# A change to a kernel

A Trainium2 kernel in Tile. Each change is traced through the code before it is run; then its result is given, and at the end why.

## The inputs

The reference program's inputs, by name, type and shape:

~~~text
x: float32 [8, 256, 512]
fside_S2_0: float32 [256]
ctx_2048: float32 [8, 256, 512]
mask_BxSx4224_bf0: bool [8, 256, 1056]
L0_attn_Wq: float32 [512, 512]
L0_attn_Wk: float32 [128, 512]
L0_attn_Wv: float32 [128, 512]
L0_attn_Wo: float32 [512, 512]
L0_attn_lambda_q1: float32 [16]
L0_attn_lambda_k1: float32 [16]
L0_attn_lambda_q2: float32 [16]
L0_attn_lambda_k2: float32 [16]
L0_attn_ln_w: float32 [32]
L0_xattn_k: float32 [32, 512]
L0_ffn_gate_up_proj: float32 [8, 704, 512]
L0_ffn_down_proj: float32 [8, 512, 352]
L0_ffn_router_w: float32 [8, 512]
L1_attn_w_qkv: float32 [1536, 512]
L1_attn_w_o: float32 [512, 512]
L1_xattn_wq: float32 [512, 512]
L1_xattn_wk: float32 [512, 512]
L1_xattn_wv: float32 [512, 512]
L1_xattn_wo: float32 [512, 512]
L1_ffn_W_gate: float32 [16, 512]
L1_ffn_W_qkv: float32 [1536, 512]
~~~

## The kernel

This version passes the check below. Parts that the changes do not touch are left out, as marked.

~~~python
import math
from contextlib import ExitStack
import concourse.bass as bass
import concourse.tile as tile
from concourse import mybir
from concourse._compat import with_exitstack
from concourse.masks import make_identity
F32 = mybir.dt.float32
BF16 = mybir.dt.bfloat16
AF = mybir.ActivationFunctionType
ALU = mybir.AluOpType
AX = mybir.AxisListType
PSUM = bass.MemoryType.PSUM
P = 128
B, S, D = 8, 256, 512
NT = B * S // P
TPG = 4
NG = NT // TPG
GT = TPG * P
KB = D // P
EPS = 1e-5
FAR = 1.0e30
# ... lines 23 to 30 left out
NB = 2 * B * S // P + E - 1
# ... lines 32 to 36 left out
def decoder_kernel(ctx: ExitStack, tc: tile.TileContext, a: dict, out: bass.AP):
# ... lines 38 to 42 left out
    small = ctx.enter_context(tc.tile_pool(name="small", bufs=4))
    def x_tiles(pool):
        return [pool.tile([P, D], F32, tag=f"x{t}", name=f"x{t}") for t in range(NT)]
    rt = ctx.enter_context(tc.tile_pool(name="m_rt", bufs=1))
# ... lines 47 to 93 left out
    def load_w(slot, at, src, cols, behind=None):
        view = slot[:, at : at + KB * cols].rearrange("p (k c) -> p k c", k=KB)
        ins = nc.sync.dma_start(out=view, in_=src.rearrange("(k p) c -> p k c", p=P))
        if behind:
            wait_for(ins.ins, behind, "not among the tokens' transfers")
        return view
    def rsqrt(dst, src, scale):
        n = dst.shape[-1]
        nc.gpsimd.tensor_scalar(dst, src, scale, EPS, ALU.mult, ALU.add)
        nc.gpsimd.tensor_tensor(dst, dst, neg_half[:, :n], ALU.pow)
    def moments(mv, src):
        st = small.tile([P, 6], F32, tag="bn_st", name="bn_st")
        nc.vector.bn_stats(out=st, in_=src)
        nc.vector.bn_aggr(out=mv, in_=st)
    def norm_later(dst, src, later=lambda f: f()):
        mv = small.tile([P, 2], F32, tag="bn_mv", name="bn_mv")
        moments(mv, src)
        rstd = small.tile([P, 1], F32, tag="rstd", name="rstd")
        later(lambda: rsqrt(rstd, mv[:, 1:2], 1.0))
        return lambda: nc.vector.tensor_scalar(
            dst, src, mv[:, 0:1], rstd, ALU.subtract, ALU.mult
        )
    def layernorm(dst, src):
        norm_later(dst, src)()
    def transpose(psum, dst, src, tag="tr"):
        pt = psum.tile([P, KB, P], F32, tag=tag, name="pt")
        for k in range(KB):
            nc.tensor.transpose(pt[:, k, :], src[:, k * P : (k + 1) * P], ident)
        evacuate(dst, pt)
    def project(ps, lhsT, rhs, n=KB):
        for k in range(n):
            nc.tensor.matmul(ps, lhsT=lhsT(k), rhs=rhs(k), start=(k == 0), stop=(k == n - 1))
    MM, TR = 0.86, 0.45
    def product_steps(tile, lhsT, rhs, done):
        ps = []
        def step(k):
            if k == 0:
                ps.append(tile())
            nc.tensor.matmul(
                ps[0], lhsT=lhsT(k), rhs=rhs(k), start=(k == 0), stop=(k == KB - 1)
            )
            if k == KB - 1:
                done(ps[0])
        return [(MM, lambda k=k: step(k)) for k in range(KB)]
    def turned(pools, dst, src, tag="mm"):
        pt = pools.tile([P, KB, P], F32, tag=tag, name="pt")
        for k in range(KB):
            nc.tensor.transpose(pt[:, k, :], src[:, k * P : (k + 1) * P], ident)
        nc.scalar.copy(dst, pt)
    def turned_group(work, pools, g):
        xT = []
        def step(ti):
            if ti == 0:
                xT.append(work.tile([P, KB, GT], F32, tag="xT", name="xT", bufs=1))
# ... lines 148 to 154 stand in the diff
        def __init__(self):
            self.steps = []
        def push(self, *stages):
            self.steps.append(list(stages))
            for step in reversed(self.steps):
                step.pop(0)()
            self.steps = [step for step in self.steps if step]
        def flush(self):
            while self.steps:
                for step in reversed(self.steps):
                    step.pop(0)()
                self.steps = [step for step in self.steps if step]
    def diff_attention():
# ... lines 168 to 175 stand in the diff
            nc.sync.dma_start(
                out=wo[32 * t : 32 * t + 32],
                in_=a["L0_attn_Wo"][P * t : P * (t + 1), :].rearrange("(k d) c -> d k c", d=32),
            )
        lnw = const.tile([P, 1], F32, tag="lnw", name="lnw")
        for i in range(4):
            nc.sync.dma_start(out=lnw[32 * i : 32 * (i + 1), :], in_=a["L0_attn_ln_w"].unsqueeze(1))
        lv = const.tile([P, 4, HD0], F32, tag="lv", name="lv")
        for i, n in enumerate(("q1", "k1", "q2", "k2")):
            nc.sync.dma_start(
                out=lv[:, i, :],
                in_=a[f"L0_attn_lambda_{n}"].unsqueeze(0).broadcast_to([P, HD0]),
            )
        load_x(range(TPG, NT))
        spread_filters()
        wq = w[:, 5120:7168].rearrange("p (k c) -> p k c", k=KB)
        for i in range(KB):
            dst = wq[:, :, i * P : (i + 1) * P].rearrange("p k (n d) -> p k n d", d=HD0)
            src = wq_in.rearrange("p k (n i d) -> p k i n d", i=4, d=HD0)[:, :, i]
            for k in range(KB):
                if i % 2:
                    nc.vector.tensor_copy(dst[:, k], src[:, k])
                else:
                    nc.gpsimd.tensor_copy(dst[:, k], src[:, k])
        half = const.tile([P, 2], F32, tag="half", name="half")
        for i in range(2):
            nc.vector.tensor_reduce(
                half[:, i : i + 1],
                ident.rearrange("p (s i d) -> p s i d", i=2, d=HD0)[:, :, i, :],
                AX.XY,
                ALU.add,
            )
        quad = const.tile([P, 4], F32, tag="quad", name="quad")
        nc.vector.tensor_reduce(quad, ident.rearrange("p (t d) -> p t d", t=4), AX.X, ALU.add)
        nc.vector.tensor_scalar(
            wo, wo, lnw, 1.0 - LAMBDA_INIT, ALU.mult, ALU.mult
        )
        lam = const.tile([P, 4], F32, tag="lam", name="lam")
        lp = const.tile([P, 2, HD0], F32, tag="lp", name="lp")
        for i in range(2):
            nc.vector.tensor_tensor(lp[:, i, :], lv[:, 2 * i, :], lv[:, 2 * i + 1, :], ALU.mult)
        nc.vector.tensor_reduce(lam[:, 0:2], lp, AX.X, ALU.add)
        nc.scalar.activation(lam[:, 0:2], lam[:, 0:2], AF.Exp)
        nc.vector.tensor_tensor(lam[:, 2:3], lam[:, 1:2], lam[:, 0:1], ALU.subtract)
        nlam = const.tile([P, 1], F32, tag="nlam", name="nlam")
        nc.vector.tensor_scalar(nlam, lam[:, 2:3], LAMBDA_INIT, None, ALU.subtract)
        clear_slots(wpool)
        def prepare(work, pools, g, at, here):
            qT = work.tile([P, KB, GT], F32, tag="qT", name="qT")
            kz = work.tile([P, 2, GT], F32, tag="kz", name="kz")
            v = work.tile([P, TPG, P], F32, tag="v", name="v", bufs=3)
            xT, need = turned_group(work, pools, g)
            def values(ti, ps=[]):
                if ti == 0:
                    ps.append(pools.tile([P, TPG, P], F32, tag="mm", name="ps_v"))
                project(
                    ps[-1][:, ti, :],
                    lambda k: xT[0][:, k, ti * P : (ti + 1) * P],
                    lambda k: wv[:, k, :],
                )
                if ti == TPG - 1:
                    nc.scalar.copy(v, ps.pop())
            values_steps = [(MM, lambda ti=ti: values(ti)) for ti in range(TPG)]
            if g:
                need.append((0, values_steps))
            def keys(ps):
                for i in range(2):
                    nc.scalar.mul(kz[:, i, :], ps, half[:, i : i + 1])
            need.append(
                (
                    0,
                    product_steps(
                        lambda: pools.tile([P, GT], F32, tag="mm", name="ps_k"),
                        lambda k: wk[:, k, :],
                        lambda k: xT[0][:, k, :],
                        keys,
                    ),
                )
            )
            for c, first in enumerate((0, 1, 4, 5)):
                need.append((first, feature_block(pools, qT, xT, wq, 0, c, HD0**-0.5)))
            if g == 0:
                need.append((9, values_steps))
            if g == NG - 1:
# ... lines 260 to 267 stand in the diff
                lambda rows, c, at, n: kz[rows, c // 2 % 2, at : at + n],
                lambda k, h: v[:, k, 32 * (h % 4) : 32 * (h % 4) + 32],
            )
        cx = {}
        def load_context(work, t):
            cx[t] = work.tile([P, D], F32, tag="cx", name="cx")
            nc.sync.dma_start(out=cx[t], in_=cin[:, t, :])
        def turn_context(work, pools, t):
            c = work.tile([P, KB, P], F32, tag="cT", name="cT")
            turned(pools, c, cx.pop(t))
            nc.sync.dma_start(out=ctx_d[:, :, t * P : (t + 1) * P], in_=c)
            if t + 2 < NT:
                load_context(work, t + 2)
        def gather(work, pools, at, yT, n, c, o, r):
            k = c // 2 % 2 * 2 + c // 4
            y = yT[:, k, :]
            if c % 2 == 0:
                nc.vector.tensor_tensor(y, o, r, ALU.mult)
                return
            d = work.tile([P, S], F32, tag="second", name="second")
            nc.vector.scalar_tensor_tensor(d, o, nlam, r, ALU.mult, ALU.mult)
            nc.gpsimd.tensor_tensor(y, y, d, ALU.add)
            if n < B - 1:
                return
            sq = squares(n)[:, k, :]
            def sums():
                ps = pools.tile([P, 2, 4], F32, tag="mm", name="ps_ss")
                for i in range(2):
                    nc.tensor.matmul(
                        ps[:, i, :], lhsT=sq[:, i * P : (i + 1) * P], rhs=quad, start=True, stop=True
                    )
                rr = small.tile([P, 2 * 4], F32, tag="rr", name="rr")
                nc.vector.tensor_scalar(
                    rr, ps.rearrange("p i t -> p (i t)"), 1.0 / 32, EPS, ALU.mult, ALU.add
                )
                wide = work.tile([P, 2 * 4, 32], F32, tag="wide2", name="wide2")
                at(0, "end", lambda: nc.gpsimd.tensor_tensor(rr, rr, neg_half[:, :8], ALU.pow))
                at(1, "mid", lambda: nc.scalar.copy(wide, rr.unsqueeze(2).broadcast_to([P, 8, 32])))
                at(1, "fill", [(TR / 2, lambda: scale(wide))])
            def scale(wide):
                pt = pools.tile([P, 2, P], F32, tag="mm", name="pt_rr")
                for i in range(2):
                    nc.tensor.transpose(
                        pt[:, i, :], wide[:, 4 * i : 4 * i + 4, :].rearrange("p t d -> p (t d)"), ident
                    )
                nc.vector.tensor_tensor(y, y, pt.rearrange("p i q -> p (i q)"), ALU.mult)
                if k == 1:
                    last.extend(out_tile(work, pools, 2 * n + i, yT, at) for i in range(2))
                    for steps in last:
                        at(0, "fill", steps[: KB - 1])
                elif k == KB - 1:
                    for steps in last:
                        at(0, "fill", steps[KB - 1 :])
            at(1, "mid", lambda: nc.scalar.activation(sq, y, AF.Square))
            at(1, "fill", [(0.4, sums)])
        last = []
        def squares(n):
            n = n % 2 * KB * S
            return w[:, n : n + KB * S].rearrange("p (k s) -> p k s", k=KB)
        def out_tile(work, pools, t, yT, at):
            return out_block(pools, yT, t % 2, wo, lambda ps: add_norm_later(work, t, ps, at))
        def finish(work, pools, t0, yT, at):
            cost = 2 * (0.4 + TR + KB * MM)
            if t0 == NT - 2:
                return cost
            apart = 1 if t0 == NT - 4 else 2
            wide = {}
            sq = squares(t0 // 2)
            def norms(i):
                ps = pools.tile([P, H0], F32, tag="mm", name="ps_ss")
                for k in range(KB):
                    nc.tensor.matmul(
                        ps[:, 4 * k : 4 * k + 4], lhsT=sq[:, k, i * P : (i + 1) * P], rhs=quad, start=True, stop=True
                    )
                rr = small.tile([P, H0], F32, tag="rr", name="rr")
                nc.vector.tensor_scalar(rr, ps, 1.0 / 32, EPS, ALU.mult, ALU.add)
                def widen():
                    wide[i] = work.tile([P, H0, 32], F32, tag="wide", name="wide")
                    nc.scalar.copy(wide[i], rr.unsqueeze(2).broadcast_to([P, H0, 32]))
                def root(half):
                    r = rr[:, 8 * half : 8 * half + 8]
                    nc.gpsimd.tensor_tensor(r, r, neg_half[:, :8], ALU.pow)
                for half in range(2):
                    at(half * (apart - 1), "end", lambda half=half: root(half))
                at(apart, "end", widen)
                at(apart + 1, "fill", [(TR, lambda: scaled(i))])
            def scaled(i):
                pt = pools.tile([P, KB, P], F32, tag="mm", name="pt_rr")
                for k in range(KB):
                    nc.tensor.transpose(
                        pt[:, k, :],
                        wide[i][:, 4 * k : 4 * k + 4, :].rearrange("p t d -> p (t d)"),
                        ident,
                    )
                y = yT[:, :, i * P : (i + 1) * P]
                nc.vector.tensor_tensor(y, y, pt, ALU.mult)
# ... lines 364 to 370 stand in the diff
    def long_conv(router, load_experts, xh, ch, ps_t, meanwhile):
        skip = a["fside_S2_0"]
        with ExitStack() as st:
            work = st.enter_context(
                tc.tile_pool(name="c_work", bufs=2, side="right", reuse_waits="tile")
            )
            psum = st.enter_context(tc.tile_pool(name="c_ps", bufs=6, space=PSUM))
            sk = work.tile([P, S], F32, tag="skip", name="skip", bufs=1)
            nc.sync.dma_start(out=sk, in_=skip.unsqueeze(0).broadcast_to([P, S]))
            tokens = ctx_d.rearrange("p k (b i s) -> p k b i s", b=B, i=2)
            for i in range(2):
                for k in range(KB):
                    nc.sync.dma_start(out=ch[i][:, k], in_=tokens[:, k, :, i, :])
            def turn(t):
                transpose(ps_t, xh[t % 2][:, :, t // 2, :], x[t])
            for t in range(0, NT, 2):
                turn(t)
            route = router(work)
            shape = [P, B, NHEAD, NHEAD]
            for h in range(NH):
                i, at = divmod(h * NHEAD, P)
                hs = slice(at, at + NHEAD)
                xv, cv = xh[i], ch[i]
                wt = work.tile([P, D], F32, tag="wt", name="wt", bufs=3)
                nc.sync.dma_start(out=wt, in_=toeplitz(h))
                if h == 2:
                    load_experts()
                kv = work.tile([P, KB, B, NHEAD, NHEAD], F32, tag="kv", name="kv")
                for k in range(KB):
                    (nc.gpsimd if k == KB - 1 else nc.vector).tensor_tensor(
                        kv[:, k],
                        xv[:, k, :, hs].unsqueeze(2).broadcast_to(shape),
                        cv[:, k, :, hs].unsqueeze(3).broadcast_to(shape),
                        ALU.mult,
                    )
                u = work.tile([P, KB, B, NHEAD], F32, tag="u", name="u")
                nc.gpsimd.tensor_tensor(u, xv[:, :, :, hs], cv[:, :, :, hs], ALU.mult)
                nc.gpsimd.tensor_tensor(
                    u,
                    u,
                    sk[:, h * NHEAD : (h + 1) * NHEAD].unsqueeze(1).unsqueeze(1).broadcast_to([P, KB, B, NHEAD]),
                    ALU.mult,
                )
                us = work.tile([P, KB, B], F32, tag="us", name="us")
                nc.vector.tensor_reduce(us, u, AX.X, ALU.add)
                r = work.tile([P, KB, B, NHEAD], F32, tag="r", name="r")
                nc.gpsimd.tensor_tensor(
                    r,
                    cv[:, :, :, hs],
                    us.unsqueeze(3).broadcast_to([P, KB, B, NHEAD]),
# ... lines 421 to 455 left out
        at = pool.tile([P, m], F32, tag="fm_at", name="fm_at")
# ... lines 457 to 483 left out
    def experts(rt):
# ... lines 485 to 495 left out
        def load_gu_last(pieces):
            k = KB - 1
            gu[k] = [p[:, : E * FF].rearrange("p (e c) -> p e c", c=FF) for p in pieces]
# ... lines 499 to 507 left out
        before = rt.tile([P, P], F32, tag="before", name="before")
# ... lines 509 to 512 left out
        slots = rt.tile([P, 2, NT], mybir.dt.int32, tag="slots", name="slots")
# ... lines 514 to 528 left out
        def router(work, rows_late):
# ... lines 530 to 533 left out
            nc.gpsimd.affine_select(
# ... lines 535 to 537 left out
                fill=0.0,
# ... lines 539 to 551 left out
            def route(ps_t, xv, half):
# ... lines 553 to 573 left out
                def token_tile(i):
# ... lines 575 to 582 left out
                    xn.append(r)
# ... lines 584 to 613 left out
                def send():
# ... lines 615 to 621 left out
                    for j, oj in enumerate((o1, o2)):
# ... lines 623 to 625 left out
                        nc.vector.tensor_copy(slots[:, j, half:NT:2], sj)
                    why = "every token has its own slots"
                    for i, t in enumerate(tiles):
                        for j in range(2):
                            ins = nc.gpsimd.indirect_dma_start(
                                out=xs[:, :],
                                out_offset=bass.IndirectOffsetOnAxis(
                                    ap=slots[:, j, t : t + 1], axis=0
# ... lines 634 to 640 left out
                            if half == 0:
                                sent.append(ins.ins.name)
# ... lines 643 to 654 left out
        def block_table(ps_t, counts, half):
# ... lines 656 to 660 left out
            full = rt.tile([P, NT], F32, tag="full", name="full")
            blk = rt.tile([P, NB], F32, tag="blk", name="blk")
            for row, step in ((full, P), (blk, 1)):
                nc.gpsimd.iota(
                    row,
                    pattern=[[step, row.shape[-1]]],
# ... lines 667 to 705 left out
            row = rt.tile([P, NB], F32, tag="row", name="row_b")[:, :count]
            nc.vector.tensor_reduce(row, c, AX.X, ALU.max)
            nc.vector.tensor_tensor(row, blk, row, ALU.subtract)
# ... lines 709 to 716 left out
            else:
# ... lines 718 to 730 left out
                nc.vector.tensor_tensor(row, row, more, ALU.add)
            nc.vector.tensor_scalar(row, row, float(NT), float(P), ALU.min, ALU.mult)
            nc.vector.scalar_tensor_tensor(row, ex, float(ROWS), row, ALU.mult, ALU.add)
            for name, src in (("ex", ex), ("row", row)):
# ... lines 735 to 737 left out
        def blocks(ps_t, buffers, late_tokens, meanwhile):
            with ExitStack() as st:
# ... lines 740 to 744 left out
                def load(b):
# ... lines 746 to 754 left out
                    row = nc.values_load(
                        tables["row", half][0:1, n : n + 1],
# ... lines 757 to 762 left out
                    ins = nc.sync.dma_start(out=to, in_=xs[bass.ds(row, P), :])
                    if half == 0:
                        tc.declare_no_dep(
                            ins.ins,
                            group="dispatch1",
                            reason="all slots of these blocks are of tokens of the first half",
# ... lines 769 to 771 left out
                    xb[b] = e, row, to
# ... lines 773 to 775 left out
                for i, (f0, m) in enumerate(FCH):
# ... lines 777 to 781 left out
                    dn.append(d)
# ... lines 783 to 789 left out
                def gate_up(b):
                    e, row, _ = xb.pop(b)
                    x_b = xT.pop(b)
# ... lines 793 to 804 left out
                    behind.append((b, e, row, h))
                def down(then=lambda: None):
                    b, e, row, h = behind.pop(0)
# ... lines 808 to 817 left out
                    for i, (_, m) in enumerate(FCH):
# ... lines 819 to 830 left out
                    return nc.sync.dma_start(out=ys[bass.ds(row, P), :], in_=y).ins.name
# ... lines 832 to 890 left out
        def combine(t, buffers):
# ... lines 892 to 894 left out
            def load():
                nc.sync.dma_start(out=x[t], in_=xd[t])
                for j in range(2):
                    nc.gpsimd.indirect_dma_start(
                        out=y[j],
                        out_offset=None,
                        in_=ys[:, :],
                        in_offset=bass.IndirectOffsetOnAxis(ap=slots[:, j, t : t + 1], axis=0),
                    )
            def add(later=lambda f: f()):
                for j in range(2):
                    nc.vector.scalar_tensor_tensor(
                        x[t], y[j], v12[:, j, t : t + 1], x[t], ALU.mult, ALU.add
                    )
                norm.append(norm_later(x[t], x[t], later))
            return load, add, lambda: norm[0]()
        return clear_slots, load_experts, load_gu_last, router, blocks, combine, wide
    def causal_attention(name, prepare, finish, upb=KB, gather=None):
        engines = {
            mybir.EngineType.PE,
            mybir.EngineType.DVE,
            mybir.EngineType.Activation,
            mybir.EngineType.Pool,
        }
        with ExitStack() as st:
            work = st.enter_context(tc.tile_pool(name=f"{name}_work", bufs=2))
            ps_sc = st.enter_context(tc.tile_pool(name=f"{name}_sc", bufs=1, space=PSUM))
            ps_pv = st.enter_context(tc.tile_pool(name=f"{name}_pv", bufs=1, space=PSUM))
            pools = st.enter_context(tc.tile_pool(name=f"{name}_ps", bufs=3, space=PSUM))
            st.enter_context(tc.manual_schedule(engines=engines))
            neg, terms = [], []
            for i in range(2):
                neg.append(work.tile([P, 3, 4, upb], F32, tag=f"neg{i}", name="neg", bufs=1))
                n = work.tile([P, 2, 4, 32], BF16, tag=f"terms{i}", name="terms", bufs=1)
                nc.vector.memset(n, 0.0)
                terms.append(n)
            take = work.tile([P, upb], BF16, tag="take", name="take", bufs=1)
            with nc.allow_low_precision("zeros and ones"):
                nc.vector.tensor_reduce(
                    take, pick[:, : 3 * upb].rearrange("p (t c) -> p c t", t=3), AX.X, ALU.add
                )
            groups, negT, pT, yT = {}, {}, {}, {}
            def unit(u):
                return u // upb // 2, u // upb % 2, u % upb
            def maxima(u):
                g, b, c = unit(u)
                q, k, _ = groups[g]
                ps = ps_sc.tile([P, 4, D], F32, tag="sc", name="ps_q")
                block = ps[:, :, : 3 * P].rearrange("p s (j k) -> p s j k", j=3)
                for j, (i, keys) in enumerate(((0, 0), (1, 1), (1, 0))):
                    for s in range(4):
                        rows = slice(32 * s, 32 * s + 32)
                        nc.tensor.matmul(
                            block[:, s, j, :],
                            lhsT=q(rows, c, b * S + i * P, P),
                            rhs=k(rows, c, b * S + keys * P, P),
# ... lines 951 to 957 stand in the diff
                    out=rows,
                    in_=rows,
                    compare_op=ALU.is_ge,
                    fill=-FAR,
                    base=0,
                    pattern=[[0, 8], [-1, P]],
                    channel_multiplier=1,
                )
                return lambda: nc.vector.tensor_reduce(
                    neg[u // upb % 2][:, :, :, c], d, AX.X, ALU.max, negate=True
                )
            def split(n):
                rest = neg[n % 2]
                nc.vector.tensor_tensor(rest[:, 1], rest[:, 1], rest[:, 2], ALU.min)
                rest = rest[:, 0:2]
                for i in range(3):
                    t = terms[n % 2][:, :, :, i * upb : (i + 1) * upb]
                    nc.vector.tensor_copy(t, rest)
                    if i < 2:
                        less = work.tile([P, 2, 4, upb], F32, tag="less", name="less")
                        nc.vector.tensor_tensor(less, rest, t, ALU.subtract)
                        rest = less
            def turn(n):
                ps = pools.tile([P, 2, P], F32, tag="mm", name="ps_n")
                for i in range(2):
                    for s in range(4):
                        nc.tensor.matmul(
                            ps[32 * s : 32 * s + 32, i, :],
                            lhsT=terms[n % 2][:, i, s, :],
                            rhs=ident_b,
                            start=True,
                            stop=True,
                        )
                negT[n] = work.tile([P, S], BF16, tag="negT", name="negT")
                nc.scalar.copy(negT[n], ps.rearrange("p i c -> p (i c)"))
            def weights(u):
                g, b, c = unit(u)
                q, k, _ = groups[g]
                ps = ps_sc.tile([P, 4, D], F32, tag="sc", name="ps_k")
                block = ps[:, :, : 3 * P].rearrange("p s (j q) -> p s j q", j=3)
                for j in range(2):
                    at = 1 if j else slice(0, 3, 2)
                    for s in range(4):
                        rows = slice(32 * s, 32 * s + 32)
                        nc.tensor.matmul(
                            block[:, s, at, :],
                            lhsT=k(rows, c, b * S + j * P, P),
                            rhs=q(rows, c, b * S + j * P, P * (2 - j)),
                            start=True,
                            stop=False,
                        )
                    for s in range(4):
                        rows = slice(32 * s, 32 * s + 32)
                        nc.tensor.matmul(
                            block[:, s, at, :],
                            lhsT=take[rows, c : c + 1].broadcast_to([32, P]),
                            rhs=negT[u // upb][rows, j * P :],
# ... lines 1015 to 1019 left out
                nc.gpsimd.affine_select(
# ... lines 1021 to 1023 left out
                    fill=0.0,
# ... lines 1025 to 1028 left out
                if u < units - upb:
                    nc.gpsimd.tensor_tensor(p[:, 3], p[:, 1], p[:, 2], ALU.add)
            def products(u):
                g, b, c = unit(u)
                v = groups[g][2]
                p = pT.pop(u)
                late = u >= units - upb
# ... lines 1036 to 1048 left out
                first = p[:, 0:3:2] if late else p[:, 0:4:3]
                for j in range(2 if late else 1):
                    for s in range(4):
                        nc.tensor.matmul(
                            ps[32 * s : 32 * s + 32, 1, j * P :],
                            lhsT=ones_v,
                            rhs=p[:, 1, s, :] if j else first[:, :, s, :],
                            start=(j == 0),
                            stop=(j == 1 or not late),
                        )
                r = work.tile([P, S], F32, tag="rsum", name="rsum")
                nc.vector.reciprocal(r, ps[:, 1, :])
                if c == 0:
                    yT[u // upb] = work.tile([P, KB, S], F32, tag="yT", name="yT_b")
                if gather:
                    gather(work, pools, at, yT[u // upb], u // upb, c, ps[:, 0, :], r)
                else:
                    nc.vector.tensor_tensor(yT[u // upb][:, c, :], ps[:, 0, :], r, ALU.mult)
            upg = 2 * upb
            units = upg * NG
            wait = upb + 1
            lag = wait + 1
            now = [0]
            events = {}
            queue, after, current = [], [], []
            due = [0]
            def at(slots, place, f):
                if place == "fill":
                    after.append((now[0] + slots, f))
                    after.sort(key=lambda piece: piece[0])
                else:
                    events.setdefault((now[0] + slots, place), []).append(f)
            def happen(place):
                for f in events.pop((now[0], place), []):
                    f()
            def fill(budget):
                while budget > 0.3:
                    if not current:
                        if after and after[0][0] <= now[0]:
                            due[0] = units + 99
                            current.extend(after.pop(0)[1])
                        elif queue:
                            due[0], steps = queue.pop(0)
                            current.extend(steps)
                        else:
                            return 0.0
                    c, f = current.pop(0)
                    f()
                    budget -= c
                return budget
            def begin(g):
# ... lines 1100 to 1113 stand in the diff
                    products(u - lag)
# ... lines 1115 to 1133 stand in the diff
                    sums(u)
                    happen("mid")
# ... lines 1136 to 1146 stand in the diff
                        split(u // upb)
# ... lines 1148 to 1158 stand in the diff
                happen("start")
                happen("mid")
                fill(9.0)
                happen("end")
    def feature_block(pools, r, xT, w, at, c, scale=1.0):
        cs = slice(at + c * P, at + (c + 1) * P)
        return product_steps(
            lambda: pools.tile([P, GT], F32, tag="mm", name="ps_f"),
            lambda k: w[:, k, cs],
            lambda k: xT[0][:, k, :],
            lambda ps: nc.scalar.mul(r[:, c, :], ps, scale),
        )
    def token_block(pools, xT, w, at, ti, done):
        return product_steps(
            lambda: pools.tile([P, D], F32, tag="mm", name="ps_t"),
            lambda k: xT[0][:, k, ti * P : (ti + 1) * P],
            lambda k: w[:, k, at : at + D],
            done,
        )
    def out_block(pools, yT, i, w, done):
        return product_steps(
            lambda: pools.tile([P, D], F32, tag="mm", name="ps_o"),
            lambda k: yT[:, k, i * P : (i + 1) * P],
            lambda k: w[:, k, :],
            done,
        )
    def self_weights(w, behind):
        return load_w(w, 0, a["L1_attn_w_qkv"], 3 * D, behind), load_w(
            w, 3 * D * KB, a["L1_attn_w_o"], D, behind
        )
    def self_attention(wqkv, wo, arrive):
        for steps in zip(*[arrive(t) for t in range(TPG)]):
            for f in steps:
                f()
        def prepare(work, pools, g, at, here):
            qT = work.tile([P, KB, GT], F32, tag="qT", name="qT")
            kT = work.tile([P, KB, GT], F32, tag="kT", name="kT")
            v = work.tile([P, TPG, D], F32, tag="v", name="v_s")
            xT, need = turned_group(work, pools, g)
            for c in range(KB):
                need.append((c, feature_block(pools, qT, xT, wqkv, 0, c, HD1**-0.5)))
                need.append((c, feature_block(pools, kT, xT, wqkv, D, c)))
            if g + 1 < NG:
                for ti in range(TPG):
                    load, add, norm = arrive((g + 1) * TPG + ti)
                    first = max(0, 2 * KB * g - 1 + ti)
                    at(first - here, "end", load)
                    at(first - here + 1, "mid", lambda add=add: add(lambda f: at(0, "end", f)))
                    at(first - here + 2, "mid", norm)
            for ti in range(TPG):
                need.append(
# ... lines 1210 to 1217 left out
            return (
                need,
                lambda rows, c, at, n: qT[rows, c, at : at + n],
                lambda rows, c, at, n: kT[rows, c, at : at + n],
                lambda k, h: v[:, k, 32 * h : 32 * h + 32],
            )
        def finish(work, pools, t0, yT, at):
            for i in range(2):
                done = lambda ps, t=t0 + i: add_norm_later(work, t, ps, at)
                at(1, "fill", out_block(pools, yT, i, wo, done))
            return 2 * KB * MM
        causal_attention("s", prepare, finish)
    def cross_weights(w):
        return [
            load_w(w, i * D * KB, a[f"L1_xattn_{n}"], D)
            for i, n in enumerate(("wq", "wk", "wv", "wo"))
# ... lines 1234 to 1236 left out
    def seven_weights(work, w, eng):
        (a11, a12), (a21, a22) = quadrants(w)
        sums = [work.tile([P, 2, S], F32, tag="ws", name="ws", bufs=9) for _ in range(3)]
        eng.tensor_tensor(sums[0], a21, a22, ALU.add)
        eng.tensor_tensor(sums[1], sums[0], a11, ALU.subtract)
        eng.tensor_tensor(sums[2], a12, sums[1], ALU.subtract)
        eng.tensor_tensor(a21, a11, a21, ALU.subtract)
        return a11, a12, sums[1], a21, a22, sums[0], sums[2]
# ... lines 1245 to 1252 left out
    def seven_products(work, pools, weights, tokens, dst, token_major=False):
        def product(n):
            ps = pools.tile([P, 2, S], F32, tag="mm", name="ps_7")
            rows, cols = (tokens, weights) if token_major else (weights, tokens)
            for i in range(2):
                project(
                    ps[:, i, :],
                    lambda k: rows[n][:, k, i * P : (i + 1) * P],
# ... lines 1261 to 1277 left out
    def cross_attention(wq, wk, wv, wo):
        scale = D**-0.5
        def batch(work, pools, ps_s, n, qT, kT, v, cx, ctxT):
            q0 = n % 2 * S
            sc, sm = [], []
            def scores():
                for i in range(2):
# ... lines 1285 to 1291 left out
                    sc.append(work.tile([P, 2 * S], F32, tag="sc", name="sc_x"))
                    sm.append(small.tile([P, 1], F32, tag="xsm", name="xsm"))
                    nc.scalar.activation(sc[i], ps, AF.Exp, bias=mx, scale=scale, accum_out=sm[i])
                    nc.vector.reciprocal(sm[i], sm[i])
            def products():
# ... lines 1297 to 1299 left out
                yT.append(work.tile([P, KB, S], F32, tag="yT", name="yT_x", bufs=1))
                for f in range(0, KB, 2):
                    po = pools.tile([P, 2, S], F32, tag="pv", name="po_x", bufs=2)
# ... lines 1303 to 1310 left out
            def out():
                for i in range(2):
# ... lines 1313 to 1317 left out
                    r = work.tile([P, D], F32, tag="row", name="res")
# ... lines 1319 to 1322 left out
        with ExitStack() as st:
# ... lines 1324 to 1327 left out
            wk7 = seven_weights(work, wk, nc.gpsimd)
            wv7 = seven_weights(work, wv, nc.gpsimd)
            pipe = Pipeline()
            for g in range(NG):
                ctxs = []
                for n in range(2 * g, 2 * g + 2):
                    cx = work.tile([P, 2, D], F32, tag="cx", name="cx_x")
# ... lines 1335 to 1337 left out
                    ctxs.append((cx, ctxT))
# ... lines 1339 to 1355 left out
    def routed_weights(w):
        return load_w(w, 0, a["L1_ffn_W_qkv"], 3 * D), load_w(
            w, 3 * D * KB, a["L1_ffn_W_gate"], H1
        )
    def routed_attention(wqkv, wg):
        idx = index_row(const, H1, "idx_h")
        def prepare(work, pools, g, at, here):
# ... lines 1363 to 1393 left out
            def key(ti, ps):
# ... lines 1395 to 1404 left out
            xT, need = turned_group(work, pools, g)
            need.append((0, [(0.8, gates)]))
            need.append((0, feature_block(pools, qT, xT, wqkv, 0, 0, HD1**-0.5)))
            for ti in range(TPG):
                need.append(
                    (0, token_block(pools, xT, wqkv, D, ti, lambda ps, ti=ti: key(ti, ps)))
                )
            for c in range(1, 3):
                need.append((0, feature_block(pools, qT, xT, wqkv, 0, c, HD1**-0.5)))
            need.append((0, [(TR, keys_turned)]))
            for c in range(3, KB):
                need.append((c, feature_block(pools, qT, xT, wqkv, 0, c, HD1**-0.5)))
            for ti in range(TPG):
                need.append(
# ... lines 1419 to 1426 left out
            return (
                need,
                lambda rows, c, at, n: qT[rows, c, at : at + n],
                lambda rows, c, at, n: kT[rows, at : at + n],
                lambda k, h: v[:, k, :],
            )
        def finish(work, pools, t0, yT, at):
            def out(i):
# ... lines 1435 to 1439 left out
                at(1, "mid", lambda: nc.sync.dma_start(out=xout[:, t, :], in_=x[t]))
            for i in range(2):
                at(1, "fill", [(TR, lambda i=i: out(i))])
            return 2 * TR
# ... lines 1444 to 1507 left out
_TRANSPOSED = [
    "L0_attn_Wq",
    "L0_attn_Wk",
# ... lines 1511 to 1544 left out
~~~

## The check

Each version is built for the chip and then run in the instruction-level simulator with its race detector on. The run must end, and the outputs must be finite and agree with the reference within bounds. A version can fail by a data race, a semaphore race, a deadlock, NaN or inf, wrong values, a read of memory that it has not written, or a refusal by the build. The simulator fills memory that was never written with NaN and refuses most reads of bytes that still belong to an earlier tile. Tile gives a tile its slot at its first write; tiles of one tag take their slots in the order in which the code first writes them, while other ready work may be reordered; a deadlock over slots is found when the kernel is built.

## Change 1, to the kernel above

~~~diff
--- before.py
+++ after.py
@@ -148,7 +148,7 @@
             turned(pools, xT[0][:, :, ti * P : (ti + 1) * P], x[g * TPG + ti])
         return xT, [(0, [(TR, lambda ti=ti: step(ti))]) for ti in range(TPG)]
     def add_norm_later(work, t, ps, at):
-        r = work.tile([P, D], F32, tag="row", name="res", bufs=3)
+        r = work.tile([P, D], F32, tag="row", name="res")
         nc.vector.tensor_tensor(r, ps, x[t], ALU.add)
         at(1, "mid", norm_later(x[t], r, lambda f: at(0, "end", f)))
     class Pipeline:
@@ -168,8 +168,8 @@
         st0 = ctx.enter_context(ExitStack())
         wpool = st0.enter_context(tc.tile_pool(name="w_diff", bufs=1))
         w = wpool.tile([P, 7168], F32, tag="w", name="w_l0")
+        wk = load_w(w, 2048, a["L0_attn_Wk"], P)
         wq_in = load_w(w, 0, a["L0_attn_Wq"], D)
-        wk = load_w(w, 2048, a["L0_attn_Wk"], P)
         wv = load_w(w, 2560, a["L0_attn_Wv"], P)
         wo = w[:, 3072:5120].rearrange("p (k c) -> p k c", k=KB)
         for t in range(4):
@@ -260,8 +260,8 @@
                 for t in range(2):
                     load_context(work, t)
                 for t in range(NT):
-                    need.append((6 + t, [(TR, lambda t=t: turn_context(work, pools, t))]))
-                need.sort(key=lambda piece: piece[0])
+                    slot = 16 * g + 6 + t
+                    at(slot - here, "fill", [(TR, lambda t=t: turn_context(work, pools, t))])
             return (
                 need,
                 lambda rows, c, at, n: qT[rows, c // 4 * 2 + c % 2, at : at + n],
@@ -364,7 +364,7 @@
                 at(1, "fill", out_tile(work, pools, t0 + i, yT, at))
             at(1, "start", lambda: nc.scalar.activation(sq, yT, AF.Square))
             for i in range(2):
-                at(1 + apart * i, "fill", [(0.4, lambda i=i: norms(i))])
+                at(apart * (1 + i), "fill", [(0.4, lambda i=i: norms(i))])
             return cost
         causal_attention("a", prepare, finish, 8, gather)
         st0.close()
@@ -951,7 +951,7 @@
                             start=True,
                             stop=True,
                         )
-                d = work.tile([P, 3, 4, P], F32, tag="rows", name="rows", bufs=2 if gather else 1)
+                d = work.tile([P, 3, 4, P], F32, tag="rows", name="rows", bufs=2)
                 nc.scalar.copy(d.rearrange("p j s k -> p s j k"), block)
                 rows = d[:, 0:2].rearrange("p j s k -> p (j s) k")
                 nc.gpsimd.affine_select(
@@ -1100,14 +1100,24 @@
                 pieces, *groups[g] = prepare(work, pools, g, at, now[0])
                 queue.extend((upg * g + slot, steps) for slot, steps in pieces)
                 assert queue == sorted(queue, key=lambda piece: piece[0])
-                return sum(c for _, steps in pieces for c, _ in steps)
             def need(slot):
+                spent = 0.0
                 while (current and due[0] <= slot) or (queue and queue[0][0] <= slot):
                     while current:
-                        current.pop(0)[1]()
+                        c, f = current.pop(0)
+                        f()
+                        spent += c
                     if queue and queue[0][0] <= slot:
                         due[0], steps = queue.pop(0)
                         current.extend(steps)
+                return spent
+            def pressure(u):
+                total = most = 0.0
+                begun = [(due[0], current)] if current and due[0] < units + 99 else []
+                for slot, steps in begun + queue:
+                    total += sum(c for c, _ in steps)
+                    most = max(most, total / max(1, slot - u))
+                return most
             def sums(u):
                 nonlocal per_batch
                 if lag <= u < units + lag:
@@ -1115,19 +1125,17 @@
                     if (u - lag) % upb == upb - 1:
                         n = (u - lag) // upb
                         per_batch = finish(work, pools, 2 * n, yT.pop(n), at)
-            last_begun = units - upg - upb
-            per_group = begin(0)
+            begin(0)
+            need(0)
             per_batch = 0.0
             left = 0.0
             for u in range(units + lag + 2):
                 now[0] = u
                 happen("start")
-                need(u)
-                slots = upg if u < last_begun else units + upb // 2 - last_begun
-                rate = per_group / slots + per_batch / upb
+                rate = pressure(u) + per_batch / upb
                 if u < units:
                     largest = maxima(u)
-                    short = min(0.3 * rate, 0.8)
+                    short = max(0.0, min(0.8, rate - 1.8))
                     if rate > 2.7:
                         short += (rate - 2.7) / 2
                     left = fill(left + short)
@@ -1136,11 +1144,10 @@
                     if u >= wait:
                         weights(u - wait)
                     if u % upg == upb and u // upg + 1 < NG:
-                        per_group = begin(u // upg + 1)
+                        begin(u // upg + 1)
+                    left = fill(left + rate - short - MM) - need(u + 1)
                     if u and u % upb == 0:
                         turn(u // upb - 1)
-                    left = fill(left + rate - short - MM)
-                    need(u + 1)
                     left = fill(left + MM)
                     largest()
                     if u % upb == upb - 1:
@@ -1148,11 +1155,11 @@
                 else:
                     if u < units + wait:
                         weights(u - wait)
+                    sums(u)
+                    happen("mid")
+                    left = fill(left + rate) - need(u + 1)
                     if u == units:
                         turn(B - 1)
-                    sums(u)
-                    happen("mid")
-                    left = fill(left + rate)
                 happen("end")
             while after or current or events:
                 now[0] += 1
~~~

### Trace

1. The hunks in order:
 - `res` row: `bufs=3` becomes the pool's 2 (tag `row`).
 - Load order of `wk` and `wq_in` in `w` is swapped.
 - The 16 context turns leave the queue (`need`) and become `at(..., "fill", ...)` pieces at slots 54 to 69.
 - `norms(i)` moves from `1 + apart * i` to `apart * (1 + i)`.
 - Tag `rows` has 2 buffers everywhere.
 - `begin` returns no cost. `need` returns what it spent. `pressure` is new.
 - In the slot loop, `rate` comes from `pressure`, `short` changes, `need(0)` runs before the loop, and `turn` follows the main fill.
 - The tail loop gains `need(u + 1)`, and `turn(B - 1)` moves after the fill.

2. Weight loads. `wk` fills columns 2048:2560 and `wq_in` fills 0:2048. They are disjoint, both names exist before their readers, and the two loads need no mutual order. Closed.

3. Row buffers. `done` adds into `r`, and its last reader is issued at "mid" of the next slot. Could three rows be live? For each batch but the last `finish` yields two out tiles, and its calls come eight slots apart. The last batch's two tiles finish at slot 75 or later, while batch 6 (`finish` at 65) starts its out tiles at 69 and 70. Two rows look enough unless batch 6 slips far. `rows` at 2 adds one [P,3,4,P] F32 tile, 6144 bytes per partition, for the callers without `gather`. Their pool total cannot be formed because lines are missing.

4. Constants for attention "a": `upb` = 8, `upg` = 16, `units` = 64, `wait` = 9, `lag` = 10. Batch n calls `finish` at u = 17 + 8n. Its `yT` has tag `yT` with the pool's 2 buffers, so batch n+2 takes batch n's slot. The first write of batch n+2 is the gather of c = 0, at u = 10 + 8(n+2), which is 9 slots after `finish(n)`. Everything that touches batch n's `yT` must therefore be issued early enough. The last such accesses are `nc.vector.tensor_tensor(y, y, pt, ALU.mult)` in `scaled(1)` and the four matmuls of out tile 1.

5. Timing with `apart` = 2, offsets from `finish`: norms at +2 and +4 (were +1 and +3), scaled at +5 and +7, out tiles at +6 and +8. Each offset holds only if `fill` has budget. `per_batch` = 2·(0.4+0.45+3.44) = 8.58, so it contributes 1.07 per slot. `pressure` adds only what is queued.

6. First batch, `finish` at 17. Group 1's queue has its last due slot at 21, so slots 22 to 24 have rate 1.07.
 - Slot 22: nothing is due.
 - Slot 23: `scaled(0)`, left 0.
 - Slot 24: `scaled(1)` and out0 k=0, left −0.24. `begin(2)` also runs here.
 - Slot 25: pressure is about 15.56/8 = 1.95 and rate is 3.02. k=1 goes in the short fill, then k=2 and k=3.
 - Slot 26: out1 k=0 and 1, the gather of batch 2, then k=2 and 3.
 - Slot 27: nothing of out1 is left before `products` of c = 1.

 Does the gather at 26 block for ever? The DVE multiply of `scaled(1)` was issued at 24, before it. TensorE reaches k=3 before the `products` that would wait for `ps_pv` (`bufs=1`). Maxima at 27 comes after k=3, and `rows` has two tiles. The margin is thin but this batch closes. Batch 2 (`finish` at 33) has the same phase.

7. Batch 4, `finish` at 49. Group 3 was begun at 40 with its last due slot at 16·3+5 = 53, and `need(53)` empties the queue in slot 52. No later group exists. The context turns are now in `after`, which `pressure` never reads: `begun + queue` is empty. So from slot 53 the rate is 8.58/8 = 1.07 and `short` = max(0, 1.07 − 1.8) = 0. Each slot also brings a 0.45 context turn. Those were appended at slot 40, so the stable sort puts them ahead of finish pieces of the same slot.

8. By hand. The main fill gets left + 0.21, the last fill adds 0.86, and a step runs only when the budget exceeds 0.3.
 - 53: `norms(1)` at 0.4. Nothing else is due, so left = 0.
 - 54: ctx0 takes 1.07 to 0.62, `scaled(0)` takes it to 0.17. out0 is due at 55.
 - 55: main 0.38, ctx1, −0.07. Last fill 0.79, out0 k=0, −0.07.
 - 56: main 0.14, none. Last fill 1.00, k=1, 0.14.
 - 57: main 0.35, k=2, −0.51. Last fill 0.35, k=3, −0.51.
 - 58: first fill at −0.51 does nothing. Then `sums(58)` handles unit 48, batch 6, c = 0. Only afterwards does the last fill, 0.56, run ctx2 (due 56 and ahead of `scaled(1)`), leaving 0.11.
 - 59: the first fill at 0.11 does nothing, then `sums(59)`.

 `scaled(1)` of batch 4 thus comes no earlier than the later fills of slot 59, and out1 a slot or more after that.

9. What does the gather of slot 58 wait for? `yT[u // upb] = work.tile(...)` is batch 6's tile, first written by `nc.vector.tensor_tensor(y, o, r, ALU.mult)`. The two slots belong to batch 5, still being filled or scaled, and batch 4. Batch 4's is free only after its multiply in `scaled(1)` and out1's matmuls. That multiply is a Vector instruction behind the gather in code order, and `tc.manual_schedule(engines=engines)` includes DVE, which by its name and argument keeps that order. The Trainium skill's PSUM page calls the VectorE queue strict FIFO. The gather waits for a later instruction of its own queue. TensorE closes a second cycle: `products` of slot 59 needs the single `ps_pv` buffer that the blocked gather reads, while out1's matmuls stand behind it.

10. Is the starting value decisive? Before `scaled(1)` come ctx0, `scaled(0)`, ctx1, out0 and ctx2, 0.45·4 + 3.44 = 5.24. Slots 54 to 57 supply 4.28. A carried remainder of up to 0.3 does not bring `scaled(1)` ahead of `sums(58)`. A later `norms(1)` only delays it.

11. Remaining places. `turn` after the main fill still precedes `weights` of its batch: `turn(n)` is at 8n+8 and the first `weights` at 8n+9. It may take a third `mm` buffer beside one open block, and three exist. `turn_context` holds two `cx` tiles, and its next load follows the pop.

12. The certain fault is the lost budget for the context turns together with the later `norms`: batch 4's `yT` is still needed when batch 6 takes its slot. This is fixed by issue order and does not depend on timing in the simulator, so the build should report a deadlock over slots, before any value is computed. The residual doubt is how manual scheduling treats order on DVE, which no printed line defines.

Verdict before the run: it deadlocks (chance of passing: 10 in 100).

### Result

The version deadlocked.

~~~text
DeadlockException: Deadlock detected!
Tile full_7383 (needed by I-7385, InstIota from kernel.py::664) is waiting for a slot of tag 'full' (without tag= or offset=, a tile's tag is its name) of pool 'm_rt' (bufs=1); all of that tag's slots are held by full_6167.
Tile blk_7384 (needed by I-7386, InstIota from kernel.py::664) is waiting for a slot of tag 'blk' (without tag= or offset=, a tile's tag is its name) of pool 'm_rt' (bufs=1); all of that tag's slots are held by blk_6168.
Tile yT_b_3979 (needed by I-3980, InstTensorTensor from kernel.py::285) is waiting for a slot of tag 'yT' of pool 'a_work' (bufs=2); all of that tag's slots are held by yT_b_2830, yT_b_3429.
Tile cx_4085 (needed by I-4086, InstDMACopy from kernel.py::274) is waiting for a slot of tag 'cx' (without tag= or offset=, a tile's tag is its name) of pool 'a_work' (bufs=2); all of that tag's slots are held by cx_3793, cx_4011.
Tile ps_pv_4032 (needed by I-4033, InstMatmult from kernel.py::1042) is waiting for a slot of tag 'pv' of pool 'a_pv' (bufs=1); all of that tag's slots are held by ps_pv_3964.
If the tiles on a line above must be live at the same time, raise bufs= for their tag or give some of them another tag.
  line 1548, in kernel: with tile.TileContext(nc) as tc:
~~~

## Trying a fix

Steps 7 to 9 found it: yT_b_3979, kernel.py::285, is batch 6's tile; yT_b_2830, yT_b_3429 belong to batches 4 and 5. ps_pv_4032 is the Tensor side; cx_4085, full_7383, blk_7384 likely follow. The budget must cover ready pieces of `after`; shifting `norms` alone leaves it short.

~~~diff
--- before.py
+++ after.py
@@ -1119,4 +1119,9 @@
                     most = max(most, total / max(1, slot - u))
                 return most
+            def ready(u):
+                total = sum(c for slot, steps in after if slot <= u for c, _ in steps)
+                if due[0] == units + 99:
+                    total += sum(c for c, _ in current)
+                return total
             def sums(u):
                 nonlocal per_batch
@@ -1134,4 +1139,6 @@
                 happen("start")
                 rate = pressure(u) + per_batch / upb
+                if gather:
+                    rate = max(rate, ready(u) - left)
                 if u < units:
                     largest = maxima(u)
~~~

Batch 4's out tiles, due at 55 and 57, now finish in those slots, before `sums(58)`; batch 5's last ends at 65, before the gather at 66. At most two `row` tiles stay live, and three `mm` buffers suffice. Only attention "a" gets the larger budget. Remaining risks are the space for the second `rows` tile elsewhere and an unseen fault in the later attentions. Chance of passing: 77 in 100.

The patched version deadlocked.

~~~text
DeadlockException: Deadlock detected!
Tile full_7383 (needed by I-7385, InstIota from kernel.py::664) is waiting for a slot of tag 'full' (without tag= or offset=, a tile's tag is its name) of pool 'm_rt' (bufs=1); all of that tag's slots are held by full_6167.
Tile blk_7384 (needed by I-7386, InstIota from kernel.py::664) is waiting for a slot of tag 'blk' (without tag= or offset=, a tile's tag is its name) of pool 'm_rt' (bufs=1); all of that tag's slots are held by blk_6168.
Tile cx_3718 (needed by I-3719, InstDMACopy from kernel.py::274) is waiting for a slot of tag 'cx' (without tag= or offset=, a tile's tag is its name) of pool 'a_work' (bufs=2); all of that tag's slots are held by cx_2696, cx_2698.
[cut]
~~~

### A second try, on top of the first

The first patch fell short: a budget did not guarantee a slot. The message, cut after cx_3718, shows context turn 0's load at kernel.py::274 waiting behind cx_2696 and cx_2698, the first two context tiles; full_7383 and blk_7384 are later waits. The blocker is likely in the cut part. Recounted, `fill` must empty an open queue block before a ready piece, and `ready` omits that block. For batch 3, due at 45, `norms(1)` slips to 46, behind feature block 0. Then `widen` moves to 48 and `scaled(1)` to 49, where another block keeps it out. `sums(50)` then asks for batch 3's `yT` slot before that multiply is issued. The repair issues every due `after` piece in its slot, which `settle` does in both loops for all three attentions, keeping the change's offsets.

~~~diff
--- before.py
+++ after.py
@@ -1119,9 +1119,14 @@
                     most = max(most, total / max(1, slot - u))
                 return most
-            def ready(u):
-                total = sum(c for slot, steps in after if slot <= u for c, _ in steps)
-                if due[0] == units + 99:
-                    total += sum(c for c, _ in current)
-                return total
+            def settle():
+                spent = 0.0
+                while (after and after[0][0] <= now[0]) or (current and due[0] == units + 99):
+                    if not current:
+                        due[0] = units + 99
+                        current.extend(after.pop(0)[1])
+                    c, f = current.pop(0)
+                    f()
+                    spent += c
+                return spent
             def sums(u):
                 nonlocal per_batch
@@ -1139,6 +1144,4 @@
                 happen("start")
                 rate = pressure(u) + per_batch / upb
-                if gather:
-                    rate = max(rate, ready(u) - left)
                 if u < units:
                     largest = maxima(u)
@@ -1156,5 +1159,5 @@
                     if u and u % upb == 0:
                         turn(u // upb - 1)
-                    left = fill(left + MM)
+                    left = fill(left + MM) - settle()
                     largest()
                     if u % upb == upb - 1:
@@ -1168,4 +1171,5 @@
                     if u == units:
                         turn(B - 1)
+                    left -= settle()
                 happen("end")
             while after or current or events:
~~~

Offsets from `finish` are now exact: `scaled(1)` at 7 and out tile 1 at 8, before the gather at 9. In the last batch two partial out tiles and one sum fill the three `mm` buffers. Both out tiles of a batch may end in one slot, holding two `row` tiles, which is the limit. The left-out lines of the routed attention and the space for the second `rows` tile remain doubtful. Chance of passing: 77 in 100.

The patched version passed the check.

The run confirms `settle` together with the changed offsets, both `row` buffers and both `rows` buffers; it was not run on a chip. It cures the fault by writing due `after` pieces within their slot. It gives up spreading them, and a whole open queue block may go first. "`scaled(1)` at 7 and out tile 1 at 8" is false for batch 6: there `apart` is 1, giving 4 and 5. The first try's run did not test its forecast for batch 4: `cx_2696` and `cx_2698` were still held, so it stopped before context turn 0 had freed a tile. The cut message does not show the tile that blocked it, so the slip of batch 3 rests on a hand count alone, and `settle` outside attention "a" was not tested alone.

## Why change 1 failed

A tile of tag `yT` gets its slot at its first write, so, on the engines that keep code order, no access to the tile of the batch two before may stand behind that write or behind an instruction that waits for it. That order is inferred from the name and argument of `manual_schedule`. Before the change `per_group` counted the context turns, 29.64/28 + 1.07 = 2.13 per slot, `need` forced them out when due, and `norms(1)` came one slot earlier.

The first repair's failure points, by the second try's count, to a further rule: a due piece also waits for the queue block that `current` holds. A larger budget moves the point at which such a block is open and promises no slot, while a forced drain does.

On a chip. The build stops while the instructions are being ordered, so no program exists and nothing reaches a chip.

The trace in hindsight. The verdict before the run was right. Steps 7 to 9 decided it and hold. Recounted, slot 59's main fill has 0.32 and runs `scaled(1)`, and its last fill runs ctx3; this fits `cx_4011` before `ps_pv_4032` and `cx_4085` after it. Step 9's order on DVE rested on the name and argument of `manual_schedule`. The result fits it but does not settle it, since TensorE's order alone would close the cycle. Step 6 called the margin of the early batches thin, but it counted only batch 0, took batch 2 to be like it, and left out batches 1 and 3, which have another phase. The hand count puts the first try's deadlock at batch 3, under that try's pacing. Step 3's two row buffers passed in the patched version, where due out tiles are written in their slot; with the old pacing they stay unproven.

To carry over. When work moves from a budgeted queue to an event list, recompute the per-slot budget from what the pacing function still counts, the open block included. Then check, for each tag, that the last reader of the old tile is written before the first write that needs its slot; where that has to hold, either show by a count that the budget covers it in every batch, or force it by the slot.
